# A change to a kernel

A Trainium2 kernel in Tile for eight cores. Each change is traced through the code before it is run; then its result is given, and at the end why.

## The inputs

From the reference program:

~~~python
kernel_name = 'mk_adj_preln_d4_adj_r2_586047'
~~~

The reference program's inputs, by name, type and shape, before any split over the cores:

~~~text
x: bfloat16 [4096, 128]
adj: bfloat16 [4096, 4096]
L0_gnn_weight: bfloat16 [128, 128]
L0_gnn_bias: bfloat16 [128]
L1_gnn_W: bfloat16 [128, 128]
L1_gnn_b: bfloat16 [128]
L2_gnn_W_in: bfloat16 [128, 128]
L2_gnn_W_out: bfloat16 [128, 128]
L3_gnn_W1: bfloat16 [128, 128]
L3_gnn_b1: bfloat16 [128]
L3_gnn_W2: bfloat16 [128, 128]
L3_gnn_b2: bfloat16 [128]
~~~

## The kernel

This version passes the check below. Parts that the changes do not touch are left out, as marked.

~~~python
import math
from contextlib import ExitStack
import numpy as np
import concourse.bass as bass
import concourse.tile as tile
from concourse import mybir
F32 = mybir.dt.float32
BF16 = mybir.dt.bfloat16
U32 = mybir.dt.uint32
ALU = mybir.AluOpType
ACT = mybir.ActivationFunctionType
AX = mybir.AxisListType
N_CORES = 8
N = 4096
F = 128
R = N // N_CORES
H = 2
T = 2
KT = N // 128
HR = R // H
MAXNORM = 1.0 - 0.004
ART_MAX = 0.5 * math.log((1.0 + MAXNORM) / (1.0 - MAXNORM))
ONE_MINUS = float(np.float32(1.0 - 1e-7))
MIN_NORM2 = 1e-30
SMALL = 1e-3
LN_SHIFT = 36
U16 = mybir.dt.uint16
LNEXP = "natural_log_exp_and_others"
def input_shard_spec():
    return {"x": (("core_a", "core_b", "hbm"), None)}
def kernel(tc, ins, outs):
    nc = tc.nc
    adj = ins["adj"]
    out = outs[0]
    hd_dram = nc.dram_tensor("hd_table", [N, F], BF16)
    V, S, G, PE = nc.vector, nc.scalar, nc.gpsimd, nc.tensor
    with ExitStack() as st:
        st.enter_context(tc.manual_schedule(engines={mybir.EngineType.PE}))
        const = st.enter_context(tc.tile_pool(name="const", bufs=1))
        big = st.enter_context(tc.tile_pool(name="big", bufs=1))
        gat = st.enter_context(tc.tile_pool(name="gat", bufs=1))
        small = st.enter_context(tc.tile_pool(name="small", bufs=1))
        psum_cm = ExitStack()
        ps = psum_cm.enter_context(tc.tile_pool(name="ps", bufs=1, space=bass.MemoryType.PSUM))
        early = ExitStack()
        work = early.enter_context(tc.tile_pool(name="work", bufs=1))
        gearly = early.enter_context(tc.tile_pool(name="gearly", bufs=1))
        pid = nc.sync.partition_id()
        def acc_tile(cols, name):
            return ps.tile([128, cols], F32, name=name, tag="acc", bufs=3)
        def sm_tile(shape, dt, name):
            return ps.tile(shape, dt, name=name, tag="sm", bufs=3)
        def nosync(later, earlier):
            tc.add_manual_dep(
                later.ins, earlier.ins.name,
                mybir.DependencyInfo(mybir.DependencyClass.NoSync, mybir.DependencyReason.DATA), reason="table order",
            )
        xs = [const.tile([128, T, F], F32, name=f"xs{h}") for h in range(H)]
        x_bf = const.tile([128, H, T, F], BF16, name="x_bf")
# ... lines 60 to 64 left out
        for name in ("L0_gnn_weight", "L1_gnn_W", "L2_gnn_W_in", "L2_gnn_W_out", "L3_gnn_W1", "L3_gnn_W2"):
            w[name] = const.tile([128, F], BF16, name="w_" + name)
        S.dma_start(out=w["L0_gnn_weight"][:], in_=ins["L0_gnn_weight"][:, :])
        bias_b = const.tile([128, F], BF16, name="bias_b")
        S.dma_start(out=bias_b[:], in_=ins["L0_gnn_bias"][:].partition_broadcast(128))
        bias_c = const.tile([128, 1], BF16, name="bias_c")
        S.dma_start(out=bias_c[:], in_=ins["L0_gnn_bias"][:].unsqueeze(1))
        S.preload_act_table_set(LNEXP)
        stage_cm = tc.tile_pool(name="stage", bufs=1)
        stage = stage_cm.__enter__()
        a_nat = [stage.tile([128, H, T, 1024], BF16, name=f"a_nat{c}") for c in range(4)]
# ... lines 76 to 83 left out
        b_l1 = const.tile([1, T, F], BF16, name="b_l1")
        for t in range(T):
            nc.sync.dma_start(out=b_l1[:, t], in_=ins["L1_gnn_b"][:].unsqueeze(0))
        b1c = const.tile([128, 1], BF16, name="b1c")
        nc.sync.dma_start(out=b1c[:], in_=ins["L3_gnn_b1"][:].unsqueeze(1))
        b2_b = const.tile([128, F], BF16, name="b2_b")
        nc.sync.dma_start(out=b2_b[:], in_=ins["L3_gnn_b2"][:].partition_broadcast(128))
        ident = const.tile([128, 128], BF16, name="ident")
        ones_t = const.tile([128, 128], BF16, name="ones_t")
        wide = const.tile([128, 512], BF16, name="wide")
        G.memset(ones_t[:], 1.0)
        V.memset(wide[:], 0.0)
        G.affine_select(
            out=ident[:], in_=ones_t[:], pattern=[[-1, 128]], compare_op=ALU.is_equal, fill=0.0, base=0, channel_multiplier=1
        )
        def column(value, name, parts=128, cols=1):
            c = const.tile([parts, cols], F32, name=name)
            G.memset(c[:], value)
            return c
        eps5 = column(1e-5, "eps5")
        half_up = column(0.5 * LN_SHIFT * math.log(2.0), "half_up")
        half_dn = column(-0.5 * LN_SHIFT * math.log(2.0), "half_dn")
        word_of = const.tile([128, 4 * H * T + 1], U16, name="word_of")
        G.memset(word_of[:], 0)
        mask16 = const.tile([128, 16], BF16, name="mask16")
        HT = H * T
        aT = big.tile([128, N_CORES, H, T, R], BF16, name="aT")
        def pair(pool, shape, dt, name):
            return [pool.tile(shape, dt, name=f"{name}{h}") for h in range(H)]
        GS = [128, N_CORES, T, F]
        g_xt, g_h1 = pair(gearly, GS, BF16, "g_xt"), pair(gearly, GS, BF16, "g_h1")
        g_x1, g_h2 = pair(gearly, GS, BF16, "g_x1"), pair(gearly, GS, BF16, "g_h2")
        g_hd, g_u, g_out = pair(gat, GS, BF16, "g_hd"), pair(gat, GS, BF16, "g_u"), pair(gat, GS, BF16, "g_out")
        g_z = pair(gat, [128, N_CORES, HR], BF16, "g_z")
        g_sq = pair(gat, [128, N_CORES, HR], BF16, "g_sq")
        for h in range(H):
            V.memset(g_sq[h][:], 0.0)
        g_rho = pair(gat, [128, N_CORES, HR], BF16, "g_rho")
        MS = [128, T, F]
        m_xt, m_h1, m_x1 = pair(gat, MS, BF16, "m_xt"), pair(gat, MS, BF16, "m_h1"), pair(gat, MS, BF16, "m_x1")
        m_h2, m_hd, m_u = pair(gat, MS, BF16, "m_h2"), pair(gat, MS, BF16, "m_hd"), pair(gat, MS, BF16, "m_u")
        m_out = pair(gat, MS, BF16, "m_out")
        m_z, m_sq = pair(gat, [128, HR], BF16, "m_z"), pair(gat, [3, HR], BF16, "m_sq")
        m_rho = pair(gat, [128, HR], BF16, "m_rho")
        m_cs = gat.tile([128, N_CORES, HT], F32, name="m_cs")
        g_cs = gat.tile([128, N_CORES, HT], F32, name="g_cs")
        hd_view = [hd_dram[:, :].rearrange("(r h p t) f -> h p r t f", r=N_CORES, h=H, t=T)[h] for h in range(H)]
        dests = [b[:] for g in (g_xt, g_h1, g_x1, g_h2, g_hd, g_u, g_out, g_z) for b in g] + hd_view
        dests += [b[:] for b in g_rho] + [g_sq[h][0:3] for h in range(H)] + [g_cs[:]]
        cc = st.enter_context(
            tc.collective(replica_groups=[list(range(N_CORES))], shared_outs=dests, sems=len(dests))
        )
        free_sems = list(cc.sems)
        def gather(dst, src, pattern, how="repeat"):
            s = free_sems.pop(0)
            inc = cc.remote_dma_broadcast_einops(dst, src, remote_sem=s, **{how: pattern})
            cc.wait_inc(s, inc, acquire=[dst])
        PTF = "R p t f -> S p R t f"
        PF = "R p f -> S p R f"
        def sm(name, cols):
            return small.tile([128, cols], F32, name=name)
        def vts(o, i, s1, op0, s2=None, op1=None):
            if op1 is None:
                return V.tensor_scalar(out=o, in0=i, scalar1=s1, scalar2=None, op0=op0)
            return V.tensor_scalar(out=o, in0=i, scalar1=s1, scalar2=s2, op0=op0, op1=op1)
        def power(dst, src, e, bias=0.0):
            first = S.activation(dst, src, ACT.Ln, bias=bias)
            return first, S.activation(dst, dst, ACT.Exp, scale=e)
        def ln_norm2(dst, src):
            return S.activation(dst, src, ACT.Ln, scale=float(2.0**LN_SHIFT))
        def norm_of(dst, lnv):
            return S.activation(dst, lnv, ACT.Exp, scale=0.5, bias=half_dn[:])
        def inv_norm_of(dst, lnv):
            return S.activation(dst, lnv, ACT.Exp, scale=-0.5, bias=half_up[:])
        def layernorm_relu(dst, h, name, rscale=None, src=None, between=None):
            src = xs[h][:] if src is None else src
            bn = work.tile([128, T, 6], F32, name="bn" + name)
            mv = work.tile([128, T, 2], F32, name="mv" + name)
            rstd = work.tile([128, T], F32, name="rstd" + name)
            nb = work.tile([128, T], F32, name="nb" + name)
            for t in range(T):
                V.bn_stats(out=bn[:, t], in_=src[:, t])
            for t in range(T):
                V.bn_aggr(out=mv[:, t], in_=bn[:, t])
            ends = power(rstd[:], mv[:, :, 1], -0.5, bias=eps5[:])
            if between is not None:
                between()
            if rscale is not None:
                V.tensor_mul(rstd[:], rstd[:], rscale)
            V.scalar_tensor_tensor(out=nb[:], in0=mv[:, :, 0], scalar=-1.0, in1=rstd[:], op0=ALU.mult, op1=ALU.mult)
            S.activation(dst[:, 0], src[:, 0], ACT.Relu, bias=nb[:, 0:1], scale=rstd[:, 0:1])
            nrm = work.tile([128, F], BF16, name="nrm" + name)
            vts(nrm[:], src[:, 1], rstd[:, 1:2], ALU.mult, nb[:, 1:2], ALU.add)
            vts(dst[:, 1], nrm[:], 0.0, ALU.max)
            return ends
        def row_cols(rh):
            return lambda r, h, t: aT[:, r, h, t, rh * HR : (rh + 1) * HR]
        def half_pass(acc, g, rh, first=False, last=False, lo=0, hi=N_CORES * T):
            gt, h = g
            for i in range(lo, hi):
                r, t = divmod(i, T)
                PE.matmul(
                    acc, lhsT=gt[:, r, t], rhs=row_cols(rh)(r, h, t), start=first and i == 0,
                    stop=last and i == N_CORES * T - 1,
                )
        def both_halves(accs, g, h, first):
            ms = []
            for r in range(N_CORES):
                for t in range(T):
                    for rh in range(H):
                        ms.append(
                            PE.matmul(
                                accs[rh][:], lhsT=g[:, r, t], rhs=row_cols(rh)(r, h, t), start=first and r + t == 0,
                                stop=False,
                            )
                        )
            return ms[0]
        def big_pass(g, name, finish):
            accs = [acc_tile(HR, f"{name}{rh}") for rh in range(H)]
            both_halves(accs, g[0], 0, True)
            half_pass(accs[0][:], (g[1], 1), 0, last=True)
            half_pass(accs[1][:], (g[1], 1), 1, hi=8)
            finish(0, accs[0])
            half_pass(accs[1][:], (g[1], 1), 1, lo=8, last=True)
            finish(1, accs[1])
        def keep_warm(n):
            wt = acc_tile(512, f"warm{len(warmed)}")
            warmed.append(wt)
            for _ in range(n):
                PE.matmul(wt[:], lhsT=ones_t[:], rhs=wide[:], start=True, stop=True)
        warmed = []
        for h in range(H):
            G.tensor_copy(xs[h][:], x_bf[:, h])
        h0 = pair(work, [128, T, F], BF16, "h0")
        for h in range(H):
            layernorm_relu(h0[h], h, f"x{h}", src=x_bf[:, h])
        def tanh_over(dst, q, name, cols):
            e, rq = sm("te_" + name, cols), sm("tr_" + name, cols)
            S.activation(e[:], q, ACT.Exp, scale=-2.0)
            V.reciprocal(rq[:], q)
            vts(e[:], e[:], 1.0, ALU.add)
            V.reciprocal(e[:], e[:])
            vts(e[:], e[:], 2.0, ALU.mult, -1.0, ALU.add)
            V.scalar_tensor_tensor(out=dst, in0=e[:], scalar=MAXNORM, in1=rq[:], op0=ALU.min, op1=ALU.mult)
        w0T_ps = sm_tile([128, 128], BF16, "w0T_ps")
        keep_warm(2)
        PE.transpose(w0T_ps[:], w["L0_gnn_weight"][:], ident[:])
        w0T = const.tile([128, F], BF16, name="w0T")
        V.tensor_copy(w0T[:], w0T_ps[:])
        keep_warm(5)
        hT_ps = sm_tile([128, HT, 128], BF16, "hT_ps")
        hT = work.tile([128, HT, 128], BF16, name="hT")
        for h in range(H):
            for t in range(T):
                PE.transpose(hT_ps[:, h * T + t], h0[h][:, t], ident[:])
            V.tensor_copy(hT[:, h * T : (h + 1) * T], hT_ps[:, h * T : (h + 1) * T])
        mx = sm_tile([128, HT, F], F32, "mx")
        for i in range(HT):
            PE.matmul(mx[:, i], lhsT=hT[:, i], rhs=w0T[:], start=True, stop=True)
        un2, un, run, y2 = sm("un2", 1), sm("un", 1), sm("run", 1), sm("y2", 1)
        bsq = small.tile([128, F], F32, name="bsq")
        S.activation(bsq[:], bias_b[:], ACT.Square, accum_out=un2[:])
# ... lines 246 to 250 left out
        hb = const.tile([128, F], F32, name="hb")
        vts(hb[:], bias_b[:], run[:], ALU.mult)
        hbc = const.tile([128, 1], BF16, name="hbc")
        vts(hbc[:], bias_c[:], run[:], ALU.mult)
        V.tensor_mul(y2[:], run[:], run[:])
        V.tensor_mul(y2[:], y2[:], un2[:])
        n_pt = []
        cs_ps = acc_tile(KT, "cs_ps")
        def transpose_rows(r):
            sv = a_nat[r // 2][:, :, :, (r % 2) * R : (r % 2 + 1) * R].rearrange("p i j (h k s) -> p (i j) h k s", h=H, s=T)
            for h in range(H):
                tag, bufs = ("pt", 2) if len(n_pt) % 4 < 2 else ("acc", 3)
                n_pt.append(h)
                pt = ps.tile([128, T, HT, 128], BF16, name="pt", tag=tag, bufs=bufs)
# ... lines 265 to 280 left out
        wb = small.tile([128, 1], BF16, name="wb")
# ... lines 282 to 287 left out
        def two_artanh_over(dst, q, clip, name):
            qq, l1, l2 = sm("qq_" + name, HT), sm("l1_" + name, HT), sm("l2_" + name, HT)
            vts(l2[:], q, SMALL, ALU.max, clip, ALU.min)
            S.activation(l1[:], l2[:], ACT.Ln, bias=1.0, scale=1.0)
            S.activation(l2[:], l2[:], ACT.Ln, bias=1.0, scale=-1.0)
            vts(qq[:], q, SMALL, ALU.max)
            V.reciprocal(qq[:], qq[:])
            V.tensor_sub(l1[:], l1[:], l2[:])
            V.tensor_mul(dst, l1[:], qq[:])
        def norm(dst, n2):
            vts(n2, n2, MIN_NORM2, ALU.max)
            ln_norm2(dst, n2)
            norm_of(dst, dst)
        kap, n2h, nh, n2m, nm = sm("kap", HT), sm("n2h", HT), sm("nh", HT), sm("n2m", HT), sm("nm", HT)
        junk = work.tile([128, F], F32, name="junk")
# ... lines 303 to 322 left out
        V.scalar_tensor_tensor(out=den[:], in0=x2[:], scalar=y2[:], in1=den[:], op0=ALU.mult, op1=ALU.add)
# ... lines 324 to 327 left out
        V.scalar_tensor_tensor(out=q1[:], in0=q2[:], scalar=2.0, in1=q1[:], op0=ALU.mult, op1=ALU.add)
        V.tensor_mul(q1[:], q1[:], ca[:])
        V.scalar_tensor_tensor(out=q1[:], in0=q3[:], scalar=y2[:], in1=q1[:], op0=ALU.mult, op1=ALU.add)
# ... lines 331 to 345 left out
        tmp = work.tile([128, HT, F], F32, name="tmp")
# ... lines 347 to 358 left out
        a_col = early.enter_context(tc.tile_pool(name="acol", bufs=1)).tile(
            [128, N_CORES, H, T, R], BF16, name="a_col"
        )
        def load_cols(rs_, after):
            for r in rs_:
                for h in range(H):
                    lo = r * R + h * HR
                    d = nc.sync.dma_start(
                        out=a_col[:, r, h], in_=adj[lo : lo + HR, bass.ds(pid * R, R)].rearrange("(p t) c -> p t c", t=T)
                    )
                    tc.add_manual_dep(
                        d.ins, after.ins.name,
                        mybir.DependencyInfo(mybir.DependencyClass.Sync, mybir.DependencyReason.DATA),
                        reason="after the gather",
                    )
        sq_rows = const.tile([128, 128], BF16, name="sq_rows")
# ... lines 375 to 377 left out
        b1f = const.tile([128, 1], F32, name="b1f")
# ... lines 379 to 387 left out
        rsum_ps = ps.tile([128, 512], F32, name="rsum_ps", tag="pt", bufs=2)
        def sums(dst, src, lo, hi):
            for k in range(lo, hi):
                r, h, t = k // 4, (k // 2) % 2, k % 2
                PE.matmul(dst[:], lhsT=ones_t[:], rhs=src[:, r, h, t], start=(k == 0), stop=(k == KT - 1))
        last_lnexp = []
        def finish_l0(h, acc):
            sT = work.tile([128, HR], BF16, name=f"sT{h}")
            S.copy(sT[:], acc[:])
            rT = work.tile([128, HR], BF16, name=f"rT{h}")
            vts(rT[:], sT[:], 0.0, ALU.max)
            s2 = work.tile([128, HR], BF16, name=f"s2{h}")
            V.tensor_tensor(out=s2[:], in0=sT[:], in1=sT[:], op=ALU.mult)
            r2 = work.tile([128, HR], BF16, name=f"r2{h}")
# ... lines 402 to 436 left out
        def l1_bias(name):
            zz = [sm_tile([128, T, F], F32, f"zz{name}{h}") for h in range(H)]
            for h in range(H):
                PE.matmul(
                    zz[h][:].rearrange("p t f -> p (t f)"), lhsT=ones_t[0:1, :], rhs=b_l1[:].rearrange("o t f -> o (t f)"),
                    start=True, stop=False,
                )
            return zz
        def l1_half(zz, acc, h, name):
            nT = work.tile([128, HR], BF16, name=f"nT{name}{h}")
            V.tensor_copy(nT[:], acc[:])
            for t in range(T):
                PE.matmul(zz[h][:, t], lhsT=nT[:, t * 128 : (t + 1) * 128], rhs=w["L1_gnn_W"][:], start=False, stop=(t == T - 1))
# ... lines 450 to 454 left out
        def finish_l1a(h, acc):
            l1_half(zza, acc, h, "a")
            silus.append(S.activation(m_x1[h][:], zza[h][:], ACT.Silu))
            gather(g_x1[h][:], m_x1[h][:], PTF)
# ... lines 459 to 461 left out
        def finish_l1b(h, acc):
            l1_half(zzb, acc, h, "b")
            silus.append(S.activation(sl[h][:], zzb[h][:], ACT.Silu))
# ... lines 465 to 475 left out
        rsum_b = const.tile([1, 512], F32, name="rsum_b")
        V.tensor_copy(rsum_b[:], rsum_ps[0:1, :])
        d_b = const.tile([128, 512], F32, name="d_b")
        for i in power(d_b[:], rsum_ps[:], -0.5):
            nosync(i, to_lnexp)
        deg = const.tile([128, 2 * HT], F32, name="deg")
        V.tensor_reduce(out=deg[:, HT:], in_=g_cs[:].rearrange("p r k -> p k r"), op=ALU.add, axis=AX.X)
        o_acc = acc_tile(512, "o_acc")
        i_acc = [acc_tile(HR, f"i_acc{rh}") for rh in range(H)]
        for h in range(H):
            for i in range(N_CORES * T):
                r, t = divmod(i, T)
                PE.matmul(
                    o_acc[:], lhsT=g_h2[h][:, r, t], rhs=a_col[:, r, h, t], start=(h + i == 0),
                    stop=(h == 1 and i == N_CORES * T - 1),
                )
            if h == 0:
                deg_ps = sm_tile([128, HT], F32, "deg_ps")
                for i in range(HT):
                    PE.matmul(
                        deg_ps[:, i : i + 1], lhsT=rsum_b[0:1, i * 128 : (i + 1) * 128], rhs=one_f[:], start=True, stop=True
                    )
        V.tensor_copy(deg[:, 0:HT], deg_ps[:])
        d_nat = const.tile([128, HT], F32, name="d_nat")
        for i in power(d_nat[:], deg[:, 0:HT], -0.5):
            nosync(i, to_lnexp)
        rdeg = const.tile([128, 2 * HT], F32, name="rdeg")
        vts(rdeg[:], deg[:], 0.0, ALU.is_le)
        V.tensor_max(rdeg[:], rdeg[:], deg[:])
        V.reciprocal(rdeg[:], rdeg[:])
        rd_nat = const.tile([128, HT], F32, name="rd_nat")
        V.reciprocal(rd_nat[:], d_nat[:])
        oT = work.tile([128, 512], BF16, name="oT")
        V.tensor_copy(oT[:], o_acc[:])
        oTv = oT[:].rearrange("f (h p t) -> f h t p", h=H, t=T)
        both_halves(i_acc, g_h2[0], 0, True)
        pout, pin = [None] * H, [None] * H
        def l2_add(h, src, i0):
            for t in range(T):
                i = i0 + h * T + t
                last = V.scalar_tensor_tensor(
                    out=xs[h][:, t], in0=src[:, t], scalar=rdeg[:, i : i + 1], in1=xs[h][:, t], op0=ALU.mult, op1=ALU.add
                )
            return last
        for h in range(H):
            pout[h] = sm_tile([128, T, F], F32, f"pout{h}")
            for t in range(T):
                PE.matmul(pout[h][:, t], lhsT=oTv[:, h, t], rhs=w["L2_gnn_W_out"][:], start=True, stop=True)
            l2_add(h, pout[h], HT)
        half_pass(i_acc[0][:], (g_h2[1], 1), 0, last=True)
        iT = pair(work, [128, HR], BF16, "iT")
        S.copy(iT[0][:], i_acc[0][:])
        half_pass(i_acc[1][:], (g_h2[1], 1), 1, hi=6)
        st.enter_context(tc.manual_schedule(engines={mybir.EngineType.DVE, mybir.EngineType.Activation}))
        st.enter_context(tc.manual_schedule(engines={mybir.EngineType.Pool}))
        def into_w_in(h):
            pin[h] = sm_tile([128, T, F], F32, f"pin{h}")
            for t in range(T):
                PE.matmul(pin[h][:, t], lhsT=iT[h][:, t * 128 : (t + 1) * 128], rhs=w["L2_gnn_W_in"][:], start=True, stop=True)
        into_w_in(0)
        half_pass(i_acc[1][:], (g_h2[1], 1), 1, lo=6, last=True)
        l2_add(0, pin[0], 0)
        for h in range(H):
# ... lines 539 to 541 left out
            layernorm_relu(
                m_hd[h], h, f"c{h}", rscale=d_nat[:, h * T : (h + 1) * T],
                between=(lambda: V.tensor_copy(iT[1][:], i_acc[1][:])) if h == 0 else None,
            )
            gather(g_hd[h][:], m_hd[h][:], PTF)
        keep_warm(12)
        gather(hd_view[0], m_hd[0][:], PTF)
        early.close()
        psum_cm.close()
        ps2 = st.enter_context(tc.tile_pool(name="ps2", bufs=1, space=bass.MemoryType.PSUM))
        def half_tile(h, name):
            return ps2.tile([128, 512], F32, name=name, tag=f"o{h}", bufs=1)
        def v_tile(name):
            return ps2.tile([128, 4, HR], F32, name=name, tag="vps", bufs=3)
        def keep_warm2(n):
            wt = v_tile("warm2")[:, 0:2]
            for _ in range(n):
                PE.matmul(wt, lhsT=ones_t[:], rhs=wide[:], start=True, stop=True)
        work = st.enter_context(tc.tile_pool(name="work2", bufs=1))
        vpool = st.enter_context(tc.tile_pool(name="vpool", bufs=1))
        NCH, NBUF = 4, 2
        pk = [[vpool.tile([128, 4, HR], U32, name=f"pk{b}_{c}") for c in range(NCH)] for b in range(NBUF)]
        for b in range(NBUF):
            if b == 1:
                gather(hd_view[1], m_hd[1][:], PTF)
            for c in range(NCH):
                ch, q = divmod(c, 2)
                G.iota(pk[b][c][:], pattern=[[R, 4], [1, HR]], base=q * 4 * R + ch * HR, channel_multiplier=0)
        xb = [work.tile([128, T, F], F32, name=f"xb{h}") for h in range(H)]
        with nc.allow_low_precision("a column of the identity's blocks holds a single one"):
            mk = V.tensor_reduce(out=mask16[:], in_=ident[:].rearrange("p (g q) -> p q g", q=16), op=ALU.add, axis=AX.X)
        nosync(mk, last_add)
        own_sq = [const.tile([128, T], F32, name=f"own_sq{h}") for h in range(H)]
        def square_rows(h):
            zsq = work.tile([128, HR], F32, name=f"zsq{h}")
            S.activation(zsq[:], m_z[h][:], ACT.Square)
            PE.matmul(sq_ps[h], lhsT=mh_row[:], rhs=zsq[:], start=True, stop=True)
        def split_squares(h):
            hi = work.tile([3, HR], BF16, name=f"hi{h}")
            left = work.tile([3, HR], F32, name=f"left{h}")
            V.tensor_copy(hi[:], sq_ps[h])
            V.scalar_tensor_tensor(out=left[:], in0=hi[:], scalar=nsel1[:], in1=sq_ps[h], op0=ALU.mult, op1=ALU.add)
            V.tensor_copy(hi[:], left[:])
            V.scalar_tensor_tensor(out=m_sq[h][:], in0=hi[:], scalar=nsel2[:], in1=left[:], op0=ALU.mult, op1=ALU.add)
            gather(g_sq[h][0:3], m_sq[h][:], PF)
        accs = [v_tile(f"y_acc{rh}")[:, 0] for rh in range(H)]
        zs = v_tile("zs")
        zT_ps = [zs[:, 0], zs[:, 2]]
        sq_ps = [half_tile(0, "sq_ps0")[0:3, 0:HR], zs[0:3, 1]]
        both_halves(accs, g_hd[0], 0, True)
        half_pass(accs[0], (g_hd[1], 1), 0, last=True)
        half_pass(accs[1], (g_hd[1], 1), 1, hi=5)
        z1 = pair(work, [128, HR], F32, "z1")
        def scaled_z(h):
            yT = work.tile([128, HR], BF16, name=f"yT{h}")
            V.tensor_tensor(out=yT[:], in0=accs[h], in1=d_b[:, h * HR : (h + 1) * HR], op=ALU.mult)
            PE.matmul(zT_ps[h], lhsT=w["L3_gnn_W1"][:], rhs=yT[:], start=True, stop=True)
            S.activation(z1[h][:], zT_ps[h], ACT.Identity, bias=b1f[:])
        def leaky(h):
            z1v = z1[h][:].rearrange("f (t p) -> f t p", t=T)
            V.scalar_tensor_tensor(
                out=m_z[h][:].rearrange("f (p t) -> f t p", t=T), in0=z1v, scalar=0.1, in1=z1v, op0=ALU.mult, op1=ALU.max
            )
        scaled_z(0)
        leaky(0)
        gather(g_z[0][:], m_z[0][:], PF)
        half_pass(accs[1], (g_hd[1], 1), 1, lo=5, last=True)
        square_rows(0)
        scaled_z(1)
        split_squares(0)
        leaky(1)
        gather(g_z[1][:], m_z[1][:], PF)
        wt = half_tile(1, "warm_l3")
        for _ in range(3):
            PE.matmul(wt[:], lhsT=ones_t[:], rhs=wide[:], start=True, stop=True)
        square_rows(1)
        def own_squares(h):
            own_ps = zs[:, 3, h * T : (h + 1) * T]
            for t in range(T):
                PE.matmul(
                    own_ps[:, t : t + 1], lhsT=m_sq[h][:].rearrange("o (p t) -> o t p", t=T)[:, t], rhs=ones_t[0:3, 0:1],
                    start=True, stop=True,
                )
            vts(own_sq[h][:], own_ps, 1.0 + 2.0**-21, ALU.mult)
        mx8 = [const.tile([128, 8], F32, name=f"mx8_{i}") for i in range(HT)]
        nbr = const.tile([128, HT, 4], U32, name="nbr")
        s4 = const.tile([128, HT, 4], F32, name="s4")
        d2n = [const.tile([128, T], F32, name=f"d2n{h}") for h in range(H)]
        gr = [[vpool.tile([128, F], BF16, name=f"gr{i}_{j}") for j in range(4)] for i in range(HT)]
        deg2 = [sm(f"deg2{h}", T) for h in range(H)]
        ra = [sm(f"ra{h}", T) for h in range(H)]
        ra_bf = pair(work, [128, T], BF16, "ra_bf")
        cand = [work.tile([128, NCH, 8], F32, name=f"cand{i}") for i in range(HT)]
        o_ps = [half_tile(h, f"o_ps{h}")[:, 0:HR] for h in range(H)]
        vps = {}
        def products(i, c):
            ch, q = divmod(c, 2)
            vps[i, c] = v_tile("vps")
            lh = m_z[i // T][:].rearrange("f (p t) -> f t p", t=T)[:, i % T]
            for k in range(0, 4, 2):
                PE.matmul(
                    vps[i, c][:, k : k + 2], lhsT=lh, rhs=g_z[ch][:, q * 4 + k : q * 4 + k + 2], start=True, stop=False
                )
        def squares(i, c):
            ch, q = divmod(c, 2)
            for k in range(0, 4, 2):
                PE.matmul(
                    vps[i, c][:, k : k + 2], lhsT=sq_rows[:], rhs=g_sq[ch][:, q * 4 + k : q * 4 + k + 2], start=False, stop=True
                )
        def pack(i, c):
            S.activation(
                pk[i % NBUF][c][:].bitcast(BF16).rearrange("p c (n w) -> p c n w", w=2)[:, :, :, 1], vps[i, c][:],
                ACT.Identity, bias=own_sq[i // T][:, i % T : i % T + 1],
            )
        def best(i, c):
            V.max(out=cand[i][:, c], in_=pk[i % NBUF][c][:].bitcast(F32).rearrange("p c n -> p (c n)"))
        def best_of_tile(i):
            V.max(out=mx8[i][:], in_=cand[i][:].rearrange("p a e -> p (a e)"))
            V.tensor_copy(nbr[:, i], mx8[i][:].bitcast(U16)[:, 0:8:2])
            vts(s4[:, i], mx8[i][:].bitcast(BF16)[:, 1:8:2], -2.0, ALU.mult, 0.0, ALU.max)
        def rows_of(i, js):
            for j in js:
                G.indirect_dma_start(
                    out=gr[i][j][:], out_offset=None, in_=hd_dram[:, :],
                    in_offset=bass.IndirectOffsetOnAxis(ap=nbr[:, i, j : j + 1], axis=0),
                )
        def similarity(h):
            sv = s4[:, h * T : (h + 1) * T]
            S.activation(sv, sv, ACT.Ln, bias=eps10[:])
            S.activation(sv, sv, ACT.Exp, scale=0.5)
            S.activation(sv, sv, ACT.Exp, scale=-0.5)
        def degrees(h):
            V.tensor_reduce(out=deg2[h][:], in_=s4[:, h * T : (h + 1) * T], op=ALU.add, axis=AX.X)
            V.tensor_add(deg2[h][:], deg2[h][:], deg[:, h * T : (h + 1) * T])
        def ratios(h):
            V.tensor_mul(ra_bf[h][:], d2n[h][:], rd_nat[:, h * T : (h + 1) * T])
            V.tensor_mul(ra[h][:], d2n[h][:], rd_nat[:, h * T : (h + 1) * T])
        def scaled_rows(h):
            for t in range(T):
                vts(m_u[h][:, t], m_hd[h][:, t], ra[h][:, t : t + 1], ALU.mult)
        def ratio_rows(h):
            rho_ps = v_tile(f"rho_ps{h}")[:, 0].rearrange("p (t q) -> p t q", t=T)
            for t in range(T):
                PE.matmul(
                    rho_ps[:, t], lhsT=ra_bf[h][:, t : t + 1].to_broadcast([128, 128]), rhs=ident[:], start=True, stop=True
                )
            return rho_ps
        def ratio_copy(h, rho_ps):
            S.copy(m_rho[h][:].rearrange("m (p t) -> m t p", t=T), rho_ps)
        own_squares(0)
        steps = [(0, 0), (0, 1), (1, 0), (0, 2), (0, 3), (1, 1), (1, 2), (1, 3)]
        steps += [(i, c) for i in range(2, HT) for c in range(NCH)]
        for i, c in steps:
            if (i, c) == (0, 1):
                for h in range(H):
                    G.tensor_tensor(
                        out=xb[h][:], in0=xs[h][:], in1=b2_b[:].unsqueeze(1).to_broadcast([128, T, F]), op=ALU.add
                    )
            products(i, c)
            if (i, c) == (0, 1):
                split_squares(1)
                own_squares(1)
            squares(i, c)
            if (i, c) == (3, 2):
                rho0 = ratio_rows(0)
            pack(i, c)
            best(i, c)
            if (i, c) == (2, 1):
                similarity(0)
                degrees(0)
            if (i, c) == (2, 3):
                power(d2n[0][:], deg2[0][:], -0.5)
            done = {(1, 1): 0, (2, 0): 1, (2, 3): 2, (3, 3): 3}.get((i, c))
            if done is not None:
                best_of_tile(done)
                if done < 2:
                    rows_of(done, range(4))
            if (i, c) == (2, 3):
                ratios(0)
                scaled_rows(0)
                rows_of(2, (0,))
                gather(g_u[0][:], m_u[0][:], PTF)
                rows_of(2, (1, 2))
            if (i, c) == (3, 2):
                ratio_copy(0, rho0)
                gather(g_rho[0][:], m_rho[0][:], PF)
                rows_of(2, (3,))
        both_halves(o_ps, g_u[0], 0, True)
        similarity(1)
        degrees(1)
        power(d2n[1][:], deg2[1][:], -0.5)
        rows_of(3, (0, 1))
        ratios(1)
        scaled_rows(1)
        gather(g_u[1][:], m_u[1][:], PTF)
        ratio_copy(1, ratio_rows(1))
        gather(g_rho[1][:], m_rho[1][:], PF)
        keep_warm2(4)
        NS = HT * 4
        flat = nbr[:].rearrange("p i j -> p (i j)")
        code, core = work.tile([128, NS], U32, name="code"), work.tile([128, NS], U32, name="core")
        vts(core[:], flat, 9, ALU.logical_shift_right, 7, ALU.logical_shift_left)
        vts(code[:], flat, 1, ALU.logical_shift_right, 127, ALU.bitwise_and)
        V.tensor_tensor(out=word_of[:, 0:NS], in0=core[:], in1=code[:], op=ALU.add)
        vts(code[:], flat, HR + 1, ALU.bitwise_and)
        own = pair(work, [128, NS, 16, 2], BF16, "own")
        sel = pair(work, [128, NS, 2], BF16, "sel")
        for h in range(H):
            for k in range(2):
                vts(sel[h][:, :, k], code[:], float(h * HR + k), ALU.is_equal)
            V.tensor_tensor(
                out=own[h][:], in0=mask16[:].unsqueeze(1).unsqueeze(3).to_broadcast([128, NS, 16, 2]),
                in1=sel[h][:].unsqueeze(2).to_broadcast([128, NS, 16, 2]), op=ALU.mult,
            )
        rg = pair(work, [128, NS * 16 + 2], U32, "rg")
        rho4 = pair(work, [128, NS], F32, "rho4")
        def look_up(h):
            G.indirect_copy(
                rg[h][:], g_rho[h][:].rearrange("p r n -> p (r n)").bitcast(U32), word_of[:], i_know_this_is_slow=True
            )
        def pick(h, lo, hi):
            v = rg[h][:, lo * 16 : hi * 16].bitcast(BF16).rearrange("p (s q) -> p s q", q=32)
            o = own[h][:, lo:hi].rearrange("p s q k -> p s (q k)")
            V.tensor_tensor(out=o, in0=v, in1=o, op=ALU.mult)
            V.tensor_reduce(out=rho4[h][:, lo:hi], in_=o, op=ALU.add, axis=AX.X)
        for h in range(H):
            look_up(h)
            if h == 0:
                pick(0, 0, NS)
        rows_of(3, (2, 3))
        cw = work.tile([128, NS], F32, name="cw")
        for h in range(H):
            half_pass(o_ps[h], (g_u[1], 1), h)
        dg = [vpool.tile([128, 4, 128], BF16, name=f"dg{i}") for i in range(HT)]
        oo = pair(work, [128, HR], BF16, "oo")
        def weights(h):
            lo, hi = h * T * 4, (h + 1) * T * 4
            pick(1, lo, hi)
            V.tensor_add(rho4[1][:, lo:hi], rho4[1][:, lo:hi], rho4[0][:, lo:hi])
            V.tensor_mul(cw[:, lo:hi], rho4[1][:, lo:hi], s4[:].rearrange("p i j -> p (i j)")[:, lo:hi])
            for t in range(T):
                for j in range(4):
                    i = h * T + t
                    wt = cw[:, i * 4 + j : i * 4 + j + 1]
                    if j == 1 or (j == 3 and t == 1):
                        S.mul(dg[i][:, j], ident[:], wt)
                    else:
                        vts(dg[i][:, j], ident[:], wt, ALU.mult)
        def add_nearest(i):
            h, t = divmod(i, T)
            for j in range(4):
                PE.matmul(
                    o_ps[h][:, t * 128 : (t + 1) * 128], lhsT=gr[i][j][:], rhs=dg[i][:, j], start=False,
                    stop=(t == T - 1 and j == 3),
                )
# ... lines 797 to 801 left out
        for h in range(H):
            if h == 1:
                add_nearest(3)
            S.copy(oo[h][:], o_ps[h])
            f_ps = v_tile(f"f_ps{h}")[:, 0].rearrange("p (t f) -> p t f", t=T)
            for t in range(T):
                PE.matmul(f_ps[:, t], lhsT=oo[h][:, t * 128 : (t + 1) * 128], rhs=w["L3_gnn_W2"][:], start=True, stop=True)
            for t in range(T):
                V.scalar_tensor_tensor(
                    out=m_out[h][:, t], in0=f_ps[:, t], scalar=d2n[h][:, t : t + 1], in1=xb[h][:, t], op0=ALU.mult, op1=ALU.add
                )
            gather(g_out[h][:], m_out[h][:], PTF)
            nc.sync.dma_start(
                out=out[:, :].rearrange("(r h p t) f -> h p r (t f)", r=N_CORES, h=H, t=T)[h],
                in_=g_out[h][:].rearrange("p r t f -> p r (t f)"),
            )
~~~

## The check

Each version is built for the chip and then run in the instruction-level simulator with its race detector on. The run must end, and the outputs must be finite and agree with the reference within bounds. A version can fail by a data race, a semaphore race, a deadlock, NaN or inf, wrong values, a read of memory that it has not written, or a refusal by the build. The simulator fills memory that was never written with NaN and refuses most reads of bytes that still belong to an earlier tile. Tile gives a tile its slot at its first write; tiles of one tag take their slots in the order in which the code first writes them, while other ready work may be reordered; a deadlock over slots is found when the kernel is built.

## Change 1, to the kernel above

~~~diff
--- before.py
+++ after.py
@@ -103,8 +103,9 @@
         eps5 = column(1e-5, "eps5")
         half_up = column(0.5 * LN_SHIFT * math.log(2.0), "half_up")
         half_dn = column(-0.5 * LN_SHIFT * math.log(2.0), "half_dn")
-        word_of = const.tile([128, 4 * H * T + 1], U16, name="word_of")
-        G.memset(word_of[:], 0)
+        word_of = [const.tile([128, 4 * H * T + 1], U16, name=f"word_of{k}") for k in range(2)]
+        for k in range(2):
+            G.memset(word_of[k][:], 0)
         mask16 = const.tile([128, 16], BF16, name="mask16")
         HT = H * T
         aT = big.tile([128, N_CORES, H, T, R], BF16, name="aT")
@@ -118,18 +119,19 @@
         g_sq = pair(gat, [128, N_CORES, HR], BF16, "g_sq")
         for h in range(H):
             V.memset(g_sq[h][:], 0.0)
-        g_rho = pair(gat, [128, N_CORES, HR], BF16, "g_rho")
+        g_rho = gat.tile([128, HT, N_CORES, 128], BF16, name="g_rho")
         MS = [128, T, F]
         m_xt, m_h1, m_x1 = pair(gat, MS, BF16, "m_xt"), pair(gat, MS, BF16, "m_h1"), pair(gat, MS, BF16, "m_x1")
         m_h2, m_hd, m_u = pair(gat, MS, BF16, "m_h2"), pair(gat, MS, BF16, "m_hd"), pair(gat, MS, BF16, "m_u")
         m_out = pair(gat, MS, BF16, "m_out")
         m_z, m_sq = pair(gat, [128, HR], BF16, "m_z"), pair(gat, [3, HR], BF16, "m_sq")
-        m_rho = pair(gat, [128, HR], BF16, "m_rho")
+        m_rho = gat.tile([128, HT, 128], BF16, name="m_rho")
         m_cs = gat.tile([128, N_CORES, HT], F32, name="m_cs")
         g_cs = gat.tile([128, N_CORES, HT], F32, name="g_cs")
         hd_view = [hd_dram[:, :].rearrange("(r h p t) f -> h p r t f", r=N_CORES, h=H, t=T)[h] for h in range(H)]
-        dests = [b[:] for g in (g_xt, g_h1, g_x1, g_h2, g_hd, g_u, g_out, g_z) for b in g] + hd_view
-        dests += [b[:] for b in g_rho] + [g_sq[h][0:3] for h in range(H)] + [g_cs[:]]
+        dests = [b[:] for g in (g_xt, g_h1, g_x1, g_h2, g_hd, g_out, g_z) for b in g] + hd_view
+        dests += [g_u[0][:]] + [g_u[1][:, :, t] for t in range(T)]
+        dests += [g_rho[:, i] for i in range(HT)] + [g_sq[h][0:3] for h in range(H)] + [g_cs[:]]
         cc = st.enter_context(
             tc.collective(replica_groups=[list(range(N_CORES))], shared_outs=dests, sems=len(dests))
         )
@@ -611,10 +613,11 @@
         split_squares(0)
         leaky(1)
         gather(g_z[1][:], m_z[1][:], PF)
-        wt = half_tile(1, "warm_l3")
-        for _ in range(3):
-            PE.matmul(wt[:], lhsT=ones_t[:], rhs=wide[:], start=True, stop=True)
-        square_rows(1)
+        warm_l3 = half_tile(1, "warm_l3")
+        def keep_warm3(n):
+            for _ in range(n):
+                PE.matmul(warm_l3[:], lhsT=ones_t[:], rhs=wide[:], start=True, stop=True)
+        keep_warm3(4)
         def own_squares(h):
             own_ps = zs[:, 3, h * T : (h + 1) * T]
             for t in range(T):
@@ -626,11 +629,10 @@
         mx8 = [const.tile([128, 8], F32, name=f"mx8_{i}") for i in range(HT)]
         nbr = const.tile([128, HT, 4], U32, name="nbr")
         s4 = const.tile([128, HT, 4], F32, name="s4")
-        d2n = [const.tile([128, T], F32, name=f"d2n{h}") for h in range(H)]
+        d2n = const.tile([128, HT], F32, name="d2n")
         gr = [[vpool.tile([128, F], BF16, name=f"gr{i}_{j}") for j in range(4)] for i in range(HT)]
-        deg2 = [sm(f"deg2{h}", T) for h in range(H)]
-        ra = [sm(f"ra{h}", T) for h in range(H)]
-        ra_bf = pair(work, [128, T], BF16, "ra_bf")
+        deg2, ra = sm("deg2", HT), sm("ra", HT)
+        ra_bf = work.tile([128, HT], BF16, name="ra_bf")
         cand = [work.tile([128, NCH, 8], F32, name=f"cand{i}") for i in range(HT)]
         o_ps = [half_tile(h, f"o_ps{h}")[:, 0:HR] for h in range(H)]
         vps = {}
@@ -665,30 +667,46 @@
                     out=gr[i][j][:], out_offset=None, in_=hd_dram[:, :],
                     in_offset=bass.IndirectOffsetOnAxis(ap=nbr[:, i, j : j + 1], axis=0),
                 )
-        def similarity(h):
-            sv = s4[:, h * T : (h + 1) * T]
+        groups = [(0, 2), (2, 3), (3, 4)]
+        def similarity(lo, hi):
+            sv = s4[:, lo:hi]
             S.activation(sv, sv, ACT.Ln, bias=eps10[:])
             S.activation(sv, sv, ACT.Exp, scale=0.5)
             S.activation(sv, sv, ACT.Exp, scale=-0.5)
-        def degrees(h):
-            V.tensor_reduce(out=deg2[h][:], in_=s4[:, h * T : (h + 1) * T], op=ALU.add, axis=AX.X)
-            V.tensor_add(deg2[h][:], deg2[h][:], deg[:, h * T : (h + 1) * T])
-        def ratios(h):
-            V.tensor_mul(ra_bf[h][:], d2n[h][:], rd_nat[:, h * T : (h + 1) * T])
-            V.tensor_mul(ra[h][:], d2n[h][:], rd_nat[:, h * T : (h + 1) * T])
-        def scaled_rows(h):
-            for t in range(T):
-                vts(m_u[h][:, t], m_hd[h][:, t], ra[h][:, t : t + 1], ALU.mult)
-        def ratio_rows(h):
-            rho_ps = v_tile(f"rho_ps{h}")[:, 0].rearrange("p (t q) -> p t q", t=T)
-            for t in range(T):
+        def degrees(lo, hi):
+            V.tensor_reduce(out=deg2[:, lo:hi], in_=s4[:, lo:hi], op=ALU.add, axis=AX.X)
+            V.tensor_add(deg2[:, lo:hi], deg2[:, lo:hi], deg[:, lo:hi])
+        def roots(lo, hi):
+            power(d2n[:, lo:hi], deg2[:, lo:hi], -0.5)
+        def ratios(lo, hi):
+            V.tensor_mul(ra_bf[:, lo:hi], d2n[:, lo:hi], rd_nat[:, lo:hi])
+            V.tensor_mul(ra[:, lo:hi], d2n[:, lo:hi], rd_nat[:, lo:hi])
+        def scaled_rows(lo, hi):
+            for i in range(lo, hi):
+                vts(m_u[i // T][:, i % T], m_hd[i // T][:, i % T], ra[:, i : i + 1], ALU.mult)
+        def ratio_rows(lo, hi):
+            rho_ps = v_tile(f"rho_ps{lo}")[:, 0].rearrange("p (t q) -> p t q", t=T)
+            for i in range(lo, hi):
                 PE.matmul(
-                    rho_ps[:, t], lhsT=ra_bf[h][:, t : t + 1].to_broadcast([128, 128]), rhs=ident[:], start=True, stop=True
+                    rho_ps[:, i - lo], lhsT=ra_bf[:, i : i + 1].to_broadcast([128, 128]), rhs=ident[:], start=True, stop=True
                 )
             return rho_ps
-        def ratio_copy(h, rho_ps):
-            S.copy(m_rho[h][:].rearrange("m (p t) -> m t p", t=T), rho_ps)
+        def ratio_copy(lo, hi, rho_ps):
+            S.copy(m_rho[:, lo:hi], rho_ps[:, 0 : hi - lo])
+        def send_ratios(lo, hi):
+            for i in range(lo, hi):
+                gather(g_rho[:, i], m_rho[:, i], PF)
+        def send_scaled(t):
+            gather(g_u[1][:, :, t], m_u[1][:, t], PF)
+        def tile_pass(t):
+            for r in range(N_CORES):
+                for rh in range(H):
+                    PE.matmul(o_ps[rh], lhsT=g_u[1][:, r, t], rhs=row_cols(rh)(r, 1, t), start=False, stop=False)
+        products(0, 0)
+        square_rows(1)
         own_squares(0)
+        split_squares(1)
+        squares(0, 0)
         steps = [(0, 0), (0, 1), (1, 0), (0, 2), (0, 3), (1, 1), (1, 2), (1, 3)]
         steps += [(i, c) for i in range(2, HT) for c in range(NCH)]
         for i, c in steps:
@@ -697,68 +715,90 @@
                     G.tensor_tensor(
                         out=xb[h][:], in0=xs[h][:], in1=b2_b[:].unsqueeze(1).to_broadcast([128, T, F]), op=ALU.add
                     )
-            products(i, c)
+            if (i, c) != (0, 0):
+                products(i, c)
+                squares(i, c)
             if (i, c) == (0, 1):
-                split_squares(1)
                 own_squares(1)
-            squares(i, c)
             if (i, c) == (3, 2):
-                rho0 = ratio_rows(0)
+                rho0 = ratio_rows(*groups[0])
             pack(i, c)
+            if (i, c) == (3, 1):
+                similarity(*groups[1])
+                degrees(*groups[1])
+            if (i, c) == (3, 2):
+                roots(*groups[1])
+                ratio_copy(*groups[0], rho0)
+                send_ratios(*groups[0])
+                ratios(*groups[1])
+                scaled_rows(*groups[1])
+                rows_of(2, (3,))
+                send_scaled(0)
             best(i, c)
-            if (i, c) == (2, 1):
-                similarity(0)
-                degrees(0)
-            if (i, c) == (2, 3):
-                power(d2n[0][:], deg2[0][:], -0.5)
             done = {(1, 1): 0, (2, 0): 1, (2, 3): 2, (3, 3): 3}.get((i, c))
             if done is not None:
                 best_of_tile(done)
                 if done < 2:
                     rows_of(done, range(4))
+            if (i, c) == (2, 1):
+                similarity(*groups[0])
+                degrees(*groups[0])
             if (i, c) == (2, 3):
-                ratios(0)
-                scaled_rows(0)
+                roots(*groups[0])
+                ratios(*groups[0])
+                scaled_rows(*groups[0])
                 rows_of(2, (0,))
                 gather(g_u[0][:], m_u[0][:], PTF)
                 rows_of(2, (1, 2))
-            if (i, c) == (3, 2):
-                ratio_copy(0, rho0)
-                gather(g_rho[0][:], m_rho[0][:], PF)
-                rows_of(2, (3,))
+            if (i, c) == (3, 3):
+                ratio_copy(*groups[1], ratio_rows(*groups[1]))
+                send_ratios(*groups[1])
         both_halves(o_ps, g_u[0], 0, True)
-        similarity(1)
-        degrees(1)
-        power(d2n[1][:], deg2[1][:], -0.5)
         rows_of(3, (0, 1))
-        ratios(1)
-        scaled_rows(1)
-        gather(g_u[1][:], m_u[1][:], PTF)
-        ratio_copy(1, ratio_rows(1))
-        gather(g_rho[1][:], m_rho[1][:], PF)
-        keep_warm2(4)
+        similarity(*groups[2])
+        degrees(*groups[2])
+        roots(*groups[2])
+        ratios(*groups[2])
+        scaled_rows(*groups[2])
+        ratio_copy(*groups[2], ratio_rows(*groups[2]))
+        send_ratios(*groups[2])
+        send_scaled(1)
+        tile_pass(0)
+        keep_warm2(2)
         NS = HT * 4
         flat = nbr[:].rearrange("p i j -> p (i j)")
-        code, core = work.tile([128, NS], U32, name="code"), work.tile([128, NS], U32, name="core")
-        vts(core[:], flat, 9, ALU.logical_shift_right, 7, ALU.logical_shift_left)
-        vts(code[:], flat, 1, ALU.logical_shift_right, 127, ALU.bitwise_and)
-        V.tensor_tensor(out=word_of[:, 0:NS], in0=core[:], in1=code[:], op=ALU.add)
-        vts(code[:], flat, HR + 1, ALU.bitwise_and)
+        def word(name, dt=U32):
+            return work.tile([128, NS], dt, name=name)
+        core, part, tile_, par = word("core"), word("part"), word("tile_"), word("par")
+        hbit = word("hbit")
+        vts(core[:], flat, 9, ALU.logical_shift_right, 6, ALU.logical_shift_left)
+        vts(part[:], flat, 2, ALU.logical_shift_right, 63, ALU.bitwise_and)
+        vts(hbit[:], flat, 7, ALU.logical_shift_right, 2, ALU.bitwise_and)
+        vts(tile_[:], flat, 1, ALU.bitwise_and)
+        vts(par[:], flat, 1, ALU.logical_shift_right, 1, ALU.bitwise_and)
+        V.tensor_tensor(out=word_of[1][:, 0:NS], in0=core[:], in1=part[:], op=ALU.add)
+        V.tensor_tensor(out=tile_[:], in0=tile_[:], in1=hbit[:], op=ALU.add)
+        vts(hbit[:], tile_[:], 2.0, ALU.min, 512.0, ALU.mult)
+        V.tensor_tensor(out=word_of[0][:, 0:NS], in0=word_of[1][:, 0:NS], in1=hbit[:], op=ALU.add)
+        inside = [word(f"inside{k}", F32) for k in range(2)]
+        vts(inside[0][:], tile_[:], 3.0, ALU.is_lt)
+        vts(inside[1][:], tile_[:], 3.0, ALU.is_equal)
         own = pair(work, [128, NS, 16, 2], BF16, "own")
         sel = pair(work, [128, NS, 2], BF16, "sel")
-        for h in range(H):
+        for h in range(2):
             for k in range(2):
-                vts(sel[h][:, :, k], code[:], float(h * HR + k), ALU.is_equal)
+                V.scalar_tensor_tensor(
+                    out=sel[h][:, :, k], in0=par[:], scalar=float(k), in1=inside[h][:], op0=ALU.is_equal, op1=ALU.mult
+                )
             V.tensor_tensor(
                 out=own[h][:], in0=mask16[:].unsqueeze(1).unsqueeze(3).to_broadcast([128, NS, 16, 2]),
                 in1=sel[h][:].unsqueeze(2).to_broadcast([128, NS, 16, 2]), op=ALU.mult,
             )
         rg = pair(work, [128, NS * 16 + 2], U32, "rg")
         rho4 = pair(work, [128, NS], F32, "rho4")
+        tables = [g_rho[:, 0:3].rearrange("p i r n -> p (i r n)").bitcast(U32), g_rho[:, 3].rearrange("p r n -> p (r n)").bitcast(U32)]
         def look_up(h):
-            G.indirect_copy(
-                rg[h][:], g_rho[h][:].rearrange("p r n -> p (r n)").bitcast(U32), word_of[:], i_know_this_is_slow=True
-            )
+            G.indirect_copy(rg[h][:], tables[h], word_of[h][:], i_know_this_is_slow=True)
         def pick(h, lo, hi):
             v = rg[h][:, lo * 16 : hi * 16].bitcast(BF16).rearrange("p (s q) -> p s q", q=32)
             o = own[h][:, lo:hi].rearrange("p s q k -> p s (q k)")
@@ -770,8 +810,7 @@
                 pick(0, 0, NS)
         rows_of(3, (2, 3))
         cw = work.tile([128, NS], F32, name="cw")
-        for h in range(H):
-            half_pass(o_ps[h], (g_u[1], 1), h)
+        tile_pass(1)
         dg = [vpool.tile([128, 4, 128], BF16, name=f"dg{i}") for i in range(HT)]
         oo = pair(work, [128, HR], BF16, "oo")
         def weights(h):
@@ -808,7 +847,7 @@
                 PE.matmul(f_ps[:, t], lhsT=oo[h][:, t * 128 : (t + 1) * 128], rhs=w["L3_gnn_W2"][:], start=True, stop=True)
             for t in range(T):
                 V.scalar_tensor_tensor(
-                    out=m_out[h][:, t], in0=f_ps[:, t], scalar=d2n[h][:, t : t + 1], in1=xb[h][:, t], op0=ALU.mult, op1=ALU.add
+                    out=m_out[h][:, t], in0=f_ps[:, t], scalar=d2n[:, h * T + t : h * T + t + 1], in1=xb[h][:, t], op0=ALU.mult, op1=ALU.add
                 )
             gather(g_out[h][:], m_out[h][:], PTF)
             nc.sync.dma_start(
~~~

### Trace

1. The hunks, in order.
 - `word_of` becomes two U16 `[128,17]` tiles, both zeroed.
 - `g_rho` becomes one `[128,4,8,128]` tile and `m_rho` one `[128,4,128]`; `dests` is regrouped, with `g_u[1]` split by `t`.
 - The warm-up is renamed `warm_l3` (tag `o1`, 4 matmuls), and `square_rows(1)` leaves its place.
 - `d2n`, `deg2`, `ra`, `ra_bf` become single tiles of 4 columns.
 - The helpers take `(lo, hi)`; `send_ratios`, `send_scaled`, `tile_pass` are new. `products(0,0)`, `square_rows(1)`, `own_squares(0)`, `split_squares(1)`, `squares(0,0)` run before the loop.
 - The loop body and its tail are reordered over the groups (0,2), (2,3), (3,4).
 - Word arithmetic, masks and tables are rewritten for two unequal tables.
 - `tile_pass(1)` replaces the two `half_pass` calls; the final read is `d2n[:, h*T+t]`.

2. Is there one semaphore per gather? `dests` now holds 7 pairs (14), 2 `hd_view`, `g_u[0]` (1), two slices of `g_u[1]`, 4 of `g_rho`, 2 of `g_sq`, and `g_cs`: 26. Named gathers: 14 for the pairs, 2 for `hd_view`, 1+2 for `g_u`, 2+1+1 for `g_rho`, 2 for `g_sq`, 1 for `g_cs`: 26. `free_sems.pop(0)` gives each its own. Some early gathers are in lines left out, but the diff leaves those alone and the old count was 23, with u and rho then taking 4 against 7 now: consistent.

3. Do the gather shapes fit? `PF` is "R p f -> S p R f". Source `m_rho[:, i]` is [128,128] and destination `g_rho[:, i]` is [128,8,128]. `m_u[1][:, t]` is [128,128] and `g_u[1][:, :, t]` is [128,8,128] with a core step of 256 elements. Partitions stay in dim 0 and the last dim is a 256-byte run. The `t` slices interleave but share no byte; a coarser tracker would only add order.

4. Can the early square block stall? TensorE runs in program order: `products(0,0)` needs `g_z[0]`, sent before. `square_rows(1)` needs `zsq` from ScalarE, hence `m_z[1]` from `leaky(1)`, already ahead on VectorE. `own_squares(0)` needs `m_sq[0]` from `split_squares(0)`. VectorE then does the `own_sq[0]` write, then `split_squares(1)`, which reads the finished `sq_ps[1]`. `squares(0,0)` reads `g_sq[0]`, gathered earlier. No producer stands behind its consumer.

5. PSUM within `zs`: each `v_tile` is 4 × 1 KiB, two banks. `zs[:,0]` and `zs[0:3,1]` are bank 0; `zs[:,2]` and `zs[:,3]` are bank 1. `square_rows(1)` starts a single matmul in bank 0, and `own_squares` starts single columns in bank 1. The Trainium skill's PSUM page says a first matmul clears bits over bank and quadrants, not data; no partial sum is open in `zs`, so nothing is lost. Tile orders cross-engine accesses of one bank, so `own_squares(0)` follows the ScalarE read of `zT_ps[1]`.

6. Slots of tag `vps`, 3 buffers: `y_acc0`, `y_acc1`, `zs`, then vps(0,0), (0,1), (1,0). vps(0,0) reuses `y_acc0`, whose last read is in `scaled_z(0)`; (0,1) reuses `y_acc1`, read in `scaled_z(1)`. (1,0) needs a freed slot: that of vps(0,0) is freed by `pack(0,0)`, and the last accessors of `zs` are in `own_squares(1)`, at (0,1) just before. Later the order is (3,0), (3,1), (3,2), `rho_ps0`, (3,3), `rho_ps2`, `rho_ps3`, `warm2`, `f_ps0`, `f_ps1`. `rho_ps0` waits for `pack(3,0)`; (3,3) for `pack(3,1)`; `rho_ps2` for `pack(3,2)`; `rho_ps3` for the copy of `rho_ps0` at (3,2); `warm2` for `pack(3,3)`. All are issued earlier. Tag `o1`: `warm_l3` ends with `keep_warm3(4)`, before `o_ps1` is written.

7. Is there a cycle among ScalarE, VectorE and TensorE at the new points?
 - At (2,1) `similarity(0,2)` reads `s4` columns 0 and 1, from `best_of_tile` at (1,1) and (2,0).
 - At (2,3) `roots`, `ratios`, `scaled_rows` follow `degrees`.
 - At (3,1) ScalarE does `pack`, then `similarity(2,3)`, fed by `best_of_tile(2)`; VectorE does `degrees` and then `best(3,1)`.
 - At (3,2) TensorE's `ratio_rows(0,2)` needs `ra_bf[:,0:2]` from (2,3). ScalarE does `pack`, `roots`, `ratio_copy`; VectorE does `ratios`, `scaled_rows`, `best`.
 - At (3,3) `ratio_rows(2,3)` needs `ra_bf[:,2:3]` from (3,2).
 - Group (3,4) follows `best_of_tile(3)`.
 Every edge points backward in program order.

8. Does any peer wait for ever? The Pool queue sends both halves of group 0's ratios, `rows_of(2,(3,))`, `send_scaled(0)`, group 1's ratios, and after the loop group 2's ratio and `send_scaled(1)`, all before `look_up(0)`. Every core runs the same order, so each lookup's inputs have been sent by code that does not depend on that lookup.

9. Index arithmetic. `flat` = r·512 + h·256 + 2p + t, from the iota and the `(p t)` layout of `m_z`. For r=7, h=1, p=127, t=0 it is 4094. core = 7<<6 = 448; part = (4094>>2)&63 = 63 = p>>1; hbit = (4094>>7)&2 = 2; tile = 0+2 = 2; par = 1. `word_of[1]` = 511 and the offset is 1024, so `word_of[0]` = 1535. Table 0 has 3·8·128/2 = 1536 words: in range. For flat=0 both words are 0. For flat=4095 tile is 3, clamped to 2, so the read is 1535, and `inside[0]`=0 discards it; `inside[1]`=1 takes word 511 of table 1's 512. A middle case, r=3, h=0, p=10, t=1: flat 1557, core 192, part 5, tile 1, word 709 = 512+192+5, parity 0. All match `g_rho[:, i]` with i = h·2+t.

10. Is discarded data finite? Both lookups read fully gathered slices, and `pick` multiplies finite values by 0. Column 16 of both index tiles was zeroed. `sel` is parity times `inside`, so exactly one table and half survive, and `rho4[0]+rho4[1]` gives the value. Values stay below 2^24, so VectorE's fp32 arithmetic is exact on them, as the Trainium skill's VectorE page states. Bitwise pairs use integer immediates; `min`/`mult` and the compares use floats on separate instructions. All operands start at partition 0.

11. `ratio_rows` gives ra[q] on every partition; `m_rho[:, lo:hi]` gets `rho_ps[:, 0:hi-lo]`, now with p contiguous, agreeing with step 9. In `rho_ps0` the second start clears bits but not the first tile's finished data.

12. Accumulation in `o_ps`: `both_halves(..., True)` starts each of two separate banks once. `tile_pass(0)` and `tile_pass(1)` cover t=0,1 × 8 cores × 2 halves = 32 matmuls, equal to the two removed passes of 16. `g_u[1][:, r, t]` meets `row_cols(rh)(r,1,t)`, the same pairing. `add_nearest` closes the group; its calls partly lie in lines left out, untouched.

13. Space: `g_rho` and `m_rho` keep 8 KiB and 1 KiB. The additions are one small index tile and five more 64-byte word tiles.

14. Forecast: nothing traced fails. The riskiest new access is `look_up(0)` over the 1536-word table; `vts(hbit[:], tile_[:], 2.0, ALU.min, 512.0, ALU.mult)` bounds it, and `inside` masks the clamped rows. Residual doubt is the builder's handling of the interleaved destinations.

Verdict before the run: it passes the check (chance of passing: 86 in 100).

### Result

The version passed the check.

## Why change 1 passed

A near version read memory that it had not written, or went out of bounds:

~~~text
concourse.bass_interp.WorkerFailure: Worker process crashed during simulation: 1 (exit code 1), 2 (exit code 1), 3 (exit code 1), 4 (exit code 1), 5 (exit code 1), 6 (exit code 1), 7 (exit code 1), 8 (exit code 1)
Worker 1 raised RuntimeError: Attempt to read data for sbuf tensor d2n_1529 (id: 230) accessed memory that's uninitialized
(The other workers' errors are in this exception's `raised`, and on stderr.)
~~~

From that version to this one:

~~~diff
--- before.py
+++ after.py
@@ -724,4 +724,15 @@
                 rho0 = ratio_rows(*groups[0])
             pack(i, c)
+            if (i, c) == (3, 1):
+                similarity(*groups[1])
+                degrees(*groups[1])
+            if (i, c) == (3, 2):
+                roots(*groups[1])
+                ratio_copy(*groups[0], rho0)
+                send_ratios(*groups[0])
+                ratios(*groups[1])
+                scaled_rows(*groups[1])
+                rows_of(2, (3,))
+                send_scaled(0)
             best(i, c)
             done = {(1, 1): 0, (2, 0): 1, (2, 3): 2, (3, 3): 3}.get((i, c))
@@ -740,16 +751,4 @@
                 gather(g_u[0][:], m_u[0][:], PTF)
                 rows_of(2, (1, 2))
-            if (i, c) == (3, 0):
-                degrees(*groups[1])
-            if (i, c) == (3, 1):
-                similarity(*groups[1])
-                ratios(*groups[1])
-                scaled_rows(*groups[1])
-            if (i, c) == (3, 2):
-                ratio_copy(*groups[0], rho0)
-                roots(*groups[1])
-                send_ratios(*groups[0])
-                rows_of(2, (3,))
-                send_scaled(0)
             if (i, c) == (3, 3):
                 ratio_copy(*groups[1], ratio_rows(*groups[1]))
~~~

The weakest place is the reordered normalisation of tile 2, groups[1] = (2, 3). `ratios` reads `d2n[:, 2:3]`, and the only writer of that column is `roots(*groups[1])`; group 0's `roots` writes only columns 0 and 1. Here `similarity` and `degrees` stand at (3, 1), and `roots(*groups[1])` stands at (3, 2) ahead of `ratios(*groups[1])`. Tile therefore sees the write first and makes the VectorE read wait for ScalarE.

The near version called `ratios(*groups[1])` at (3, 1) and `roots(*groups[1])` only at (3, 2). Its read was written before the write, so it could not depend on it. The message names `d2n_1529` as uninitialized. It does not name the reading instruction, but the two `tensor_mul` in that `ratios` call are the likely ones. That version also ran `degrees` at (3, 0), before `similarity` at (3, 1), so `deg2` summed values not yet turned into similarities; the run stopped before any effect of that on the outputs could show.

The deciding rule comes from the code and the message: a tile column that VectorE reads must be written, in written order, before its first read. The rest also holds: word indices stay within 1536 and 512, and 26 destinations, each with its semaphore, match the 26 gathers counted.

On a chip. No chip run of this version is shown, and a pass in the simulator leaves that open.

The trace in hindsight. The forecast was right. Step 7 decided it: at (3,2) it has "ScalarE does `pack`, `roots`, `ratio_copy`; VectorE does `ratios`", the order the near version broke. It asked about cycles, and did not name `d2n[:, 2:3]`, and step 14 called the larger table lookup the riskiest access instead.

Recounted: 26 destinations, the old 23, word 1535, word 709, 32 matmuls and five more word tiles all hold.

Steps 2 and 12 leaned partly on lines left out, and said so. The result settles, for the simulator, the doubt about the interleaved `g_u[1]` destinations.

To carry over. When a change regroups a chain of steps by column ranges of one tile and moves them to different loop trips, check for each range that the call writing it stands before the call reading it.
